# A change to a kernel

A Trainium2 kernel in raw Bass. Each change is traced through the code before it is run; then its result is given, and at the end why.

## The inputs

From the reference program:

~~~python
kernel_name = 'mk_conv_attn_hybrid_d2_conv_nchw512_r4_3dd836'
~~~

The reference program's inputs, by name, type and shape:

~~~text
x: float32 [8, 128, 32, 32]
L0_conv_pre_g: float32 [128]
L0_conv_pre_b: float32 [128]
L0_conv_norm_g: float32 [128]
L0_conv_norm_b: float32 [128]
L0_conv_post_g: float32 [128]
L0_conv_post_b: float32 [128]
L0_conv_pos_emb: float32 [1, 128, 32, 32]
L0_conv_wq: float32 [128, 128]
L0_conv_wk: float32 [128, 128]
L0_conv_wv: float32 [128, 128]
L0_conv_wq0: float32 [64, 128]
L0_conv_wq1: float32 [64, 128]
L0_conv_wk0: float32 [64, 128]
L0_conv_wk1: float32 [64, 128]
L0_conv_wv0: float32 [64, 128]
L0_conv_wv1: float32 [64, 128]
L0_conv_sa_w1: float32 [16, 128, 1, 1]
L0_conv_sa_b1: float32 [16]
L0_conv_sa_w2: float32 [16, 16, 3, 3]
L0_conv_sa_b2: float32 [16]
L0_conv_sa_w3: float32 [1, 16, 1, 1]
L0_conv_sa_b3: float32 [1]
L0_conv_ff_w1: float32 [128, 256]
L0_conv_ff_b1: float32 [128]
L0_conv_ff_w2: float32 [128, 128]
L0_conv_ff_b2: float32 [128]
L0_conv_out_w: float32 [128, 128]
L0_conv_out_b: float32 [128]
L1_attn_w_qkv: float32 [128, 384]
L1_ffn_gate_w: float32 [128, 8]
L1_ffn_gate_b: float32 [8]
L1_ffn_w1: float32 [8, 128, 512]
L1_ffn_b1: float32 [8, 512]
L1_ffn_w2: float32 [8, 512, 128]
L1_ffn_b2: float32 [8, 128]
~~~

## The kernel

This version passes the check below. Parts that the changes do not touch are left out, as marked.

~~~python
from contextlib import ExitStack
import concourse.bass as bass
from concourse import mybir
F32 = mybir.dt.float32
BF16 = mybir.dt.bfloat16
U32 = mybir.dt.uint32
I32 = mybir.dt.int32
ACT = mybir.ActivationFunctionType
ALU = mybir.AluOpType
AX = mybir.AxisListType
P = 128
S = 1024
HALF = 512
NT = S // P
NH = 8
HD = P // NH
GH = 4
RUNS = (3, 2, 1)
PIECES = sum(RUNS)
ROWS = PIECES * HD
NE = 8
# ... lines 22 to 24 left out
MULTI = 2
MD = 64
STEPS = 16
TILES = 2 * S // P + NE - 1
GROUP = 4
GROUPS = -(-TILES // GROUP)
WBUFS = 8
VW = HD + 1
ROUTES = 2 * NT
EPS_GN, EPS_LN = 1e-6, 1e-5
SC = 0
OB = 4
SM = 5
MX = 6
# ... lines 39 to 42 left out
HEAD_BLOCKS = NH * NT * 2
ALL_BLOCKS = HEAD_BLOCKS + MULTI * NT * 2
UNIT = HEAD_BLOCKS // 4
A_FRONT = 56
# ... lines 47 to 65 stand in the diff
LAST_TILES = {0: ["tg0", "tg1"], 5: ["tg2"], 9: ["tg3"], 13: ["tg4"], 17: ["tg5"]}
LAST_RESULT = {0: ["res0", "res1"]}
SLOTS = TILES + 2
UNDER_EXPERTS = SLOT_PAIRS * (SLOTS - PAIR_SLOT)
def blocks_at(n, at, steps, first, end):
# ... lines 71 to 80 left out
def unit_of(j):
    return j // UNIT
def block_of(j):
# ... lines 84 to 97 stand in the diff
    return not name.startswith(("turn_b", "res", "pre", "norm"))
def for_last_norm(name):
    return name.startswith(LAST_NORM)
class Windows:
    def __init__(self, start={}, conv={}, parts={}, expert={}, token={}):
        self.conv, self.parts, self.expert, self.token = conv, parts, expert, token
# ... lines 104 to 106 left out
def build(nc, x, pos, wts, vecs, sa1, sa2, sa3, w1, b1, w2, b2, gw, gb, iota, out):
    NB = x.shape[0]
    ctx = ExitStack()
    with ctx:
        def sb(name, shape, dt=F32):
            return ctx.enter_context(nc.sbuf_tensor(name, shape, dt))
        def sem(name):
            return ctx.enter_context(nc.semaphore(name))
        ps = ctx.enter_context(nc.psum_tensor("ps", [P, 8, HALF], F32))
# ... lines 116 to 126 left out
        def w(name):
            return wt[:, WEIGHTS.index(name), :]
# ... lines 129 to 134 left out
        xh = sb("xh", [P, S])
        xe = sb("xe", [P, S])
        gated = sb("gated", [P, S])
        omul = gated
        ta = sb("ta", [P, S])
        tb = sb("tb", [P, S])
# ... lines 141 to 144 left out
        rem = ta
        ks = sb("ks", [ROWS + 3, 3, GH, S], BF16)
        qs = sb("qs", [ROWS + 3, 3, GH, S], BF16)
# ... lines 148 to 157 stand in the diff
        b1t = sb("b1t", [P, TILES, NC])
        keysum = sb("keysum", [P, MULTI, HALF])
        even = sb("even", [P, 1])
        k_even = sb("k_even", [P, S], BF16)
        rows_x = [prob[:, 0, 2 + k, :] for k in range(2)]
# ... lines 163 to 180 stand in the diff
        gs = sb("gs", [P, 2])
        vn = sb("vn", [P, NT])
# ... lines 183 to 186 left out
        orec = sb("orec", [P, 4, GH])
# ... lines 188 to 212 left out
        tile_at = sb("tile_at", [P, TILES, NE])
        gate = sb("gate", [P, NT, NE])
        esum = sb("esum", [P, NT])
# ... lines 216 to 223 stand in the diff
        int_used, rows_cleared = sem("int_used"), sem("rows_cleared")
        x_in = sem("x_in")
        small_full, small_free = sem("small_full"), sem("small_free")
        dve_chain = sem("dve_chain")
        parts_out = [[sem("k_out_a"), sem("q_out_a")], [sem("k_out_b"), sem("q_out_b")]]
        spread = [[sem("spread_a0"), sem("spread_a1")], [sem("spread_b0"), sem("spread_b1")]]
        blocks_ready, blocks_used, max_ready, rows_split, rows_out, rows_in = (
            {f: sem(f"{n}_{f}") for f in FAMILIES}
# ... lines 232 to 239 stand in the diff
        rows_loaded, y_stored = ([sem(f"{n}{k}") for k in range(2)] for n in ("rows_loaded", "y_stored"))
        done = {name: sem(name) for name in (
# ... lines 242 to 248 stand in the diff
            "b1t", "k_even", "slots", "gates", "gate_t", "gate_k", "weighted", "combined")}
        warmed = sem("warmed")
        out_done = sem("out_done")
        cleared = range(x_in.num, out_done.num + 1)
        def cols(h):
            return slice(h * HALF, (h + 1) * HALF)
        def two(ap):
            return ap.rearrange("p (a s) -> p a s", a=2)
        def pair(rows=P):
# ... lines 258 to 265 left out
        with nc.Block() as block:
            @block.sync
            def _(sp):
# ... lines 269 to 282 left out
            def _(pool):
                pool.memset(ks[ROWS:ROWS + 3, 1:3, :, :], 1.0).then_inc(pool_set, 1)
                pool.wait_ge(pool_set, 1)
                pool.memset(va[1][:, :, :], 1.0).then_inc(pool_set, 1)
                pool.memset(oatt[:, :, :], 1.0).then_inc(pool_set, 1)
# ... lines 288 to 292 left out
                pool.iota(int_a[:, :], [[P, TILES], [0, NE]], base=0, channel_multiplier=0).then_inc(pool_set, 1)
                pool.wait_ge(pool_set, 7)
            @block.vector
            def _(dve):
                dve.memset(conv_in[:, :, :], 0.0).then_inc(consts_set, 1)
# ... lines 298 to 304 stand in the diff
                dve.memset(both[:, :, :], 0.0).then_inc(consts_set, 1)
                dve.memset(run_a[:, :, :], 0.0).then_inc(consts_set, 1)
                dve.memset(run_b[:, :, :], 0.0).then_inc(consts_set, 1)
                dve.tensor_scalar(step_e[:, :, :], iow[:, :, :], float(P), None, ALU.mult).then_inc(consts_set, 1)
# ... lines 309 to 311 left out
                dve.tensor_scalar(tri_e[:, :, :].rearrange("p a b -> p (a b)"), int_a[:, 0:NE * NE], 0.0, float(P),
                                  ALU.is_gt, ALU.mult).then_inc(int_used, 1)
# ... lines 314 to 317 left out
                dve.memset(stripes[:, :, 0:HD], 1.0).then_inc(consts_set, 1)
                dve.memset(stripes[:, :, HD:2 * HD], 0.0).then_inc(consts_set, 1)
                dve.wait_ge(consts_set, 15)
# ... lines 321 to 327 stand in the diff
                sp.dma_start(parts_dram[a, i], parts[:, i, :, :]).then_inc(parts_out[a][i], 16)
            def spread_group(a, i, g):
                sp.wait_ge(parts_out[a][i], 16)
                for run, count in enumerate(RUNS):
                    first = sum(RUNS[0:run])
                    for j in range(count):
                        dst = (ks, qs)[i][HD * (first + j):HD * (first + j + 1), slot_of(a, g), :, :]
                        src = parts_dram[a, i, :, (j, run)[i], :].rearrange("(h two d) s -> two d h s", two=2, d=HD)
                        sp.dma_start(dst, src[g]).then_inc(spread[a][g], 16)
            def spread_max(f, u):
# ... lines 338 to 363 stand in the diff
                for j, src in enumerate((w1, w2)):
                    sp.dma_start(expert_bufs[k][:, j, :], src[:, bass.ds(e, 1), :].rearrange("p a c -> p (a c)")
                                 ).then_inc(weights_ready[k], 16)
            def load_rows(g):
                if g >= 2:
                    sp.wait_ge(small_full, small[f"tg{g - 2}"])
                elif conv:
                    sp.wait_ge(pv_done[0], 2 * STEPS)
# ... lines 372 to 380 left out
            if conv:
                spread_max("a1", 1)
# ... lines 383 to 399 stand in the diff
                    if i in (12, 16, 20):
                        store_rows(i // GROUP - 3)
# ... lines 402 to 407 left out
            if token:
                sp.wait_ge(pv_done[0], 2 * STEPS)
# ... lines 410 to 517 left out
        def tensor_program(pe, conv, experts, token, front, small):
            def start_small(name):
                if small[name] > 1:
                    pe.wait_ge(small_free, small[name] - 1)
            def max_block(f, j):
                a, first, _, _ = FAMILIES[f]
# ... lines 524 to 526 left out
                if (f, j) == ("a0", 0):
                    pe.wait_ge(spread[0][0], 16 * 2 * PIECES)
                    if token:
                        pe.wait_ge(blocks_used["b"], HEAD_BLOCKS)
                if f == "b" and j == B_EARLY:
# ... lines 532 to 548 stand in the diff
                tile = unit_of(j) * NT // 2 + t
                if d == 0:
                    pe.wait_ge(done["k_even"], 1)
                    pe.wait_ge(done["q1_b"], 1)
                    pe.wait_ge(blocks_used["a1"], ALL_BLOCKS - A_FRONT)
                if d == 1:
                    pe.wait_ge(small_free, small["vB"])
                if d == UNDER_EXPERTS + 1:
                    pe.wait_ge(gelu_done, NC * TILES)
                elif d == UNDER_EXPERTS + 2:
                    pe.wait_ge(y_used, GROUPS)
                elif d > UNDER_EXPERTS + 2:
                    pe.wait_ge(blocks_used["b"], 2 * (d - 2))
                elif d >= 2:
                    pe.wait_ge(blocks_used["b"], 2 * (d - 1))
                for i in range(2):
                    rows = slice(32 * (h + i), 32 * (h + i + 1))
                    pe.matmul(early_banks(d)[:, i, :], parts[rows, 1, 0, tile * P:(tile + 1) * P],
                              k_even[rows, cols(k)], start=True, stop=True).then_inc(blocks_ready["b"], 1)
            def transposes(bank, src, count=4, rows=P):
                for t in range(count):
                    mm = pe.transpose(ps[0:rows, bank, t * P:(t + 1) * P], src(t), w("ident"))
                return mm
            def half_product(weight, src, h, m=P):
                return pe.matmul(ps[0:m, SM, :], weight, src[:, cols(h)], start=True, stop=True)
# ... lines 574 to 577 left out
            def small_product(name):
                start_small(name)
                if name.startswith("turn"):
                    _, f, u = name.split("_")
# ... lines 582 to 584 left out
                elif name.startswith("tra"):
                    f = int(name[3:])
                    pe.wait_ge(o_taken[0], f + 1)
                    mm = transposes(SM, lambda t: oatt[:, f, t * P:(t + 1) * P])
# ... lines 589 to 604 stand in the diff
                elif name in ("kA0", "kA1", "qA0", "qA1"):
                    pe.wait_ge(done["xh_a"], 1)
                    mm = half_product(w("w" + name[0]), xh, int(name[2]))
# ... lines 608 to 622 left out
                                       start=(dy == 0), stop=(dy == 2))
                elif name in ("c30", "c31"):
# ... lines 625 to 633 stand in the diff
                elif name.startswith("trn"):
                    h = int(name[3:])
# ... lines 636 to 667 left out
                                       start=True, stop=True)
                elif name == "ff1":
# ... lines 670 to 675 stand in the diff
                    mm = pair_product(w("ff2"), tb)
                elif name == "outp":
                    pe.wait_ge(done["ff2"], 1)
# ... lines 679 to 737 left out
            if experts:
                for n in range(2 * STEPS):
                    attention_step(0, n, conv_blocks(n) if conv else [], conv)
# ... lines 741 to 748 stand in the diff
                            pe.wait_ge(mexp_done, n - 1)
# ... lines 750 to 778 stand in the diff
            def hidden(i):
                k, g = i % WBUFS, i // GROUP
                pe.wait_ge(weights_ready[k], 32 * (i // WBUFS + 1))
                pe.wait_ge(small_free, small[f"tg{g}"])
                if i >= 2:
                    pe.wait_ge(gelu_done, NC * (i - 1))
                elif conv:
                    pe.wait_ge(mexp_done, STEPS)
# ... lines 787 to 800 left out
            if experts:
                for s in range(SLOTS):
# ... lines 803 to 805 left out
                    if 1 <= s <= TILES:
                        hidden(s - 1)
                    if 2 <= s <= TILES + 1:
# ... lines 809 to 816 stand in the diff
                            early_pair(SLOT_PAIRS * (s - PAIR_SLOT) + i)
                if token:
                    for d in range(UNDER_EXPERTS, B_EARLY // 2):
                        early_pair(d)
                        if d == EARLY_TURN:
                            small_product("turn_b_0")
                if not token:
                    for name in small.token.get(0, ()):
                        small_product(name)
            if front and not token:
                small_product("pre")
# ... lines 828 to 835 left out
        def scalar_program(act, conv, experts, token, front, small):
            def half(dst, src, bias):
                act.activation(dst, src, ACT.Identity, bias=bias, scale=0.5).then_inc(small_free, 1)
            def read_small(dst, src, name, event, func=ACT.Copy, free=False, **kw):
                act.wait_ge(small_full, small[name])
                ins = act.activation(dst, src, func, **kw)
                if free or event:
                    ins.then_inc(small_free if free else done[event], 1)
            def small_product(name):
# ... lines 845 to 859 left out
                elif name in ("vA0", "vA1"):
                    h = int(name[2])
                    read_small(v_cols[0][:, 4 * h:4 * h + 4, :, 0:HD],
                               ps[:, SM, :].rearrange("p (t h d) -> p t h d", t=4, h=NH), name, "", free=True)
                elif name in ("vm0", "vm1"):
# ... lines 865 to 881 stand in the diff
                    read_small(xe[:, cols(int(name[3:]))], ps[:, SM, :], name, "", free=True)
                elif name.startswith("tg"):
                    g = int(name[2:])
                    n = min(GROUP, TILES - GROUP * g) * P
                    if g >= 2:
# ... lines 887 to 892 stand in the diff
                elif name == "outp":
                    read_small(two(tb[:, :]), pair(), name, "outp", ACT.Identity, bias=v("out_b"))
                elif name == "tr_x":
# ... lines 896 to 901 left out
            def second_part_b(name):
                i = "kq".index(name[0])
                act.wait_ge(done[f"{name[0]}_rem_b"], 1)
                act.activation(parts[:, i, 1, :], rem[:, :], ACT.Copy).then_inc(done[f"{name[0]}2_b"], 1)
# ... lines 906 to 912 left out
            def exps(a, n):
                if n >= 3:
                    act.wait_ge(pv_done[a], n - 2)
                for pr in range(2):
                    act.wait_ge(scores_ready[a], 2 * n + pr + 1)
                    act.activation(prob[:, n % 3, 2 * pr:2 * pr + 2, :], ps[:, SC + 2 * pr:SC + 2 * pr + 2, :], ACT.Exp,
                                   scale=HD ** -0.5).then_inc(exp_done[a], 1)
# ... lines 920 to 930 left out
            if conv:
                take_output(0, 3)
                for n in range(STEPS):
# ... lines 934 to 937 left out
                    act.activation(prob[:, n % 3, 0:2, :], ps[:, SC + 2 * (n % 2):SC + 2 * (n % 2) + 2, :], ACT.Exp,
                                   scale=MD ** -0.5).then_inc(mexp_done, 1)
# ... lines 940 to 984 left out
        def vector_program(dve, conv, experts, token, front, small):
# ... lines 986 to 995 left out
            def link(ins):
                note(ins)
                reduce_next()
                sync()
            def read_small(name):
                dve.wait_ge(small_full, small[name])
            def freed(name):
                reduce_next()
                dve.wait_ge(small_free, small[name])
# ... lines 1005 to 1047 left out
            def close_unit(f, j):
                u = unit_of(j)
                dve.wait_ge(blocks_used[f], j - FAMILIES[f][1] + 1)
                dve.tensor_reduce(negmax[:, u, :], blockmax[:, u, :, :], AX.X, ALU.max, negate=True
# ... lines 1052 to 1061 stand in the diff
                j = 2 * d
                h, t, k = block_of(j)
                cells = blockmax[:, unit_of(j), :, k].rearrange("p (h t) -> p h t", h=GH)
                dve.wait_ge(blocks_ready["b"], j + 2)
                dve.tensor_reduce(cells[:, h:h + 2, t], early_banks(d), AX.X, ALU.max
                                  ).then_inc(blocks_used["b"], 2)
                if (j + 1) % UNIT == UNIT - 1:
                    close_unit("b", j + 1)
            def split_max(name):
                _, f, u = name.split("_")
                u = int(u)
# ... lines 1073 to 1083 stand in the diff
                link(dve.tensor_copy(row[:, 0, :], src))
                dve.tensor_tensor(rowrem[:, :], src, row[:, 0, :], ALU.subtract).then_inc(small_free, 1)
                freed(name)
                link(dve.tensor_copy(row[:, 1, :], rowrem[:, :]))
                dve.tensor_tensor(row[:, 2, :], rowrem[:, :], row[:, 1, :], ALU.subtract).then_inc(rows_split[f], 1)
                reduce_next()
                dve.wait_ge(rows_split[f], n)
# ... lines 1091 to 1097 left out
            def small_product(name):
# ... lines 1099 to 1118 left out
                elif name.startswith("tra"):
                    g, q = h // 2, h % 2
                    read_small(name)
                    o = ps[:, SM, :].rearrange("p (t j r) -> p t j r", t=4, r=2 * HD)
                    link(dve.reciprocal(orec[:, :, :], o[:, :, :, HD]))
                    oview = by_head(tok, q, g)
# ... lines 1125 to 1141 stand in the diff
                    i = "kq".index(name[0])
                    dve.wait_ge(done[f"{name[0]}1_a"], h + 1)
                    if i == 1:
                        dve.wait_ge(done["k3_a"], h + 1)
                    dve.tensor_tensor(rem[:, cols(h)], ps[:, SM, :], parts[:, i, 0, cols(h)], ALU.subtract
                                      ).then_inc(small_free, 1)
                    freed(name)
                    dve.sem_inc(done[f"{name[0]}_rem_a"], 1)
                elif name in ("c20", "c21"):
                    dve.wait_ge(done["tanh2"], h + 1)
                    dve.wait_ge(small_free, small[name])
# ... lines 1153 to 1164 stand in the diff
                    o = ps[:, SM, :].rearrange("p (t j r) -> p t j r", t=4, r=2 * HD)
                    link(dve.reciprocal(orec[:, :, :], o[:, :, :, HD]))
                    oview = rec[:, 0:4 * GH * HD].rearrange("p (t j d) -> p t j d", t=4, d=HD)
                    dve.tensor_tensor(oview, o[:, :, :, 0:HD], orec[:, :, :].unsqueeze(3).to_broadcast([P, 4, GH, HD]),
                                      ALU.mult).then_inc(small_free, 1)
                    freed(name)
                    link(dve.tensor_tensor(by_head(toke, q, g), by_head(tok, q, g), oview, ALU.add))
                elif name == "logits":
                    read_small(name)
                    dve.tensor_tensor(logit[:, :, :], ps[:, SM, 0:NT * NE].rearrange("p (t e) -> p t e", t=NT),
                                      gbw[:, :, :], ALU.add).then_inc(small_free, 1)
# ... lines 1176 to 1265 left out
            def slots():
                read_small("slots")
                cells = ps[:, SM, 0:NT * NE].rearrange("p (t e) -> p t e", t=NT)
# ... lines 1269 to 1280 left out
                dve.tensor_copy(slot_u[:, :, :], slot_f[:, :, :]).then_inc(done["slots"], 1)
# ... lines 1282 to 1295 left out
            def take_rows(g):
                n = min(GROUP, TILES - GROUP * g) * P
                dve.wait_ge(y_ready, min(GROUP * (g + 1), TILES))
                if g >= 2:
                    dve.wait_ge(y_stored[g % 2], 16 * (g // 2))
                dve.tensor_copy(rows_y[g % 2][:, 0:n], ps[:, SC + 2 + g % 2, 0:n]).then_inc(y_used, 1)
# ... lines 1302 to 1310 left out
            def start_xh():
                group_coefs("norm")
                dve.tensor_scalar(xh[:, :], x1[:, :], ca[:, :], cb[:, :], ALU.mult, ALU.add
# ... lines 1314 to 1322 stand in the diff
                for name in names:
                    small_product(name)
# ... lines 1325 to 1333 left out
                    late = list(names[-1:])
            if conv:
# ... lines 1336 to 1356 stand in the diff
                    if s >= GROUP + 2 and (s - 2) % GROUP == 0 and s < TILES:
                        take_rows((s - 2) // GROUP - 1)
# ... lines 1359 to 1389 left out
        def run_block(img, conv, experts, token, front, small):
            with nc.Block(no_gpsimd_drain=True) as block:
                @block.sync
                def _(sp):
                    sync_program(sp, img, conv, experts, token, front, small)
                @block.gpsimd
                def _(pool):
                    pool_program(pool, conv, experts, token, front, small)
                @block.tensor
                def _(pe):
                    tensor_program(pe, conv, experts, token, front, small)
                @block.scalar
                def _(act):
                    scalar_program(act, conv, experts, token, front, small)
                @block.vector
                def _(dve):
# ... lines 1406 to 1413 left out
def kernel(**inputs):
# ... lines 1415 to 1423 left out
    ff1 = L0["ff_w1"].T
# ... lines 1425 to 1476 left out
~~~

## The check

Each version is built for the chip and then run in the instruction-level simulator with its race detector on. The run must end, and the outputs must be finite and agree with the reference within bounds. A version can fail by a data race, a semaphore race, a deadlock, NaN or inf, wrong values, a read of memory that it has not written, or a refusal by the build. The simulator fills memory that was never written with NaN and refuses most reads of bytes that still belong to an earlier tile.

## Change 1, to the kernel above

~~~diff
--- before.py
+++ after.py
@@ -47,19 +47,18 @@
 B_EARLY = 56
 FAMILIES = {"a0": (0, 0, A_FRONT, 0), "a1": (0, A_FRONT, ALL_BLOCKS, 1), "b": (1, 0, HEAD_BLOCKS, 0)}
 START_WINDOW = {0: ["pre"], 1: ["norm"]}
-CONV_WINDOW = {0: ["tro0"], 1: ["tro1", "km00"], 2: ["tro2", "km01"], 3: ["turn_a1_1", "tro3", "qm00"], 4: ["qm01"],
-               5: ["km10"], 6: ["trn0"], 7: ["trn1", "km11"], 8: ["logits", "qm10"], 9: ["tra0"], 10: ["qm11"],
-               11: ["turn_a1_2"], 12: ["slots"], 17: ["tra1"], 19: ["turn_a1_3", "trg0"], 20: ["trg1"], 22: ["b20"],
-               23: ["b21"], 25: ["tra2"], 27: ["turn_a1_4"]}
+CONV_WINDOW = {0: ["tro0"], 1: ["tro1", "km0"], 2: ["tro2", "km1"], 3: ["turn_a1_1", "tro3", "qm0"], 4: ["qm1"],
+               6: ["trn0"], 7: ["trn1"], 8: ["logits"], 9: ["tra0"], 11: ["turn_a1_2"], 12: ["slots"], 17: ["tra1"],
+               19: ["turn_a1_3", "trg0"], 20: ["trg1"], 22: ["b20"], 23: ["b21"], 25: ["tra2"], 27: ["turn_a1_4"]}
 CONV_EXTRA = {4: ["stats_e"], 5: ["norm_e"], 10: ["routes"], 14: ["gates"]}
-PARTS_WINDOW = {2: ["tra3"], 4: ["tob0"], 6: ["tob1"], 10: ["mtr0"], 12: ["mtb0"], 13: ["tg0"], 15: ["tg1"]}
-EXPERT_WINDOW = {0: ["mtr1"], 1: ["mtb1"], 2: ["ff1"], 4: ["ff2"], 5: ["tg2", "outp"], 7: ["post"], 9: ["tg3"],
-                 10: ["tr_x"], 13: ["tg4"], 14: ["tr_nb"], 15: ["kB"], 16: ["tg5", "qB"], 17: ["vB"], 25: ["turn_b_0"]}
+PARTS_WINDOW = {2: ["tra3"], 4: ["tob0"], 6: ["tob1"], 12: ["tg0"], 14: ["tg1"]}
+EXPERT_WINDOW = {1: ["ff1"], 3: ["ff2"], 4: ["tg2", "outp"], 6: ["post"], 8: ["tg3"], 9: ["tr_x"], 12: ["tg4"],
+                 13: ["tr_nb"], 14: ["kB"], 15: ["tg5", "qB"], 16: ["vB"], 25: ["turn_b_0"]}
 TOKEN_WINDOW = {1: ["pre"], 3: ["turn_b_1"], 4: ["norm"], 6: ["kA0"], 7: ["kA1"], 8: ["qA0"], 9: ["qA1"], 10: ["vA0"],
                 11: ["turn_b_2"], 12: ["vA1"], 13: ["c10"], 14: ["c11"], 15: ["vm0"], 17: ["res0", "vm1"],
                 18: ["res1"], 20: ["turn_b_3", "c20"], 21: ["c21"], 23: ["c30"], 25: ["c31"], 28: ["turn_a0_0"]}
 TOKEN_EXTRA = {0: ["start_pre"], 2: ["start_x1"], 5: ["start_xh"]}
-PAIR_SLOT = 17
+PAIR_SLOT = 16
 SLOT_PAIRS = 2
 EARLY_TURN = 18
 LAST_NORM = ("tro", "trn", "logits", "slots", "trg", "b2")
@@ -84,14 +83,14 @@
     r = j % UNIT
     if j < HEAD_BLOCKS:
         return r % GH, r // (2 * GH), r // GH % 2
-    return r // (2 * NT), r // 2 % NT, r % 2
+    return r % 2, r // 4, r // 2 % 2
 def cell_of(j):
     h, t, _ = block_of(j)
     return h * (NT // 2 if j < HEAD_BLOCKS else NT) + t
 def slot_of(a, g):
     return ((2, 0), (0, 1))[a][g]
 def adds_through(n):
-    return n // NT * (NT - 1) + max(1, n % NT)
+    return n // NT * (NT - 2) + min(NT - 2, max(1, n % NT))
 def only(table, keep):
     return {n: kept for n, names in table.items() if (kept := [x for x in names if keep(x)])}
 def for_front(name):
@@ -148,10 +147,13 @@
         va = [sb("va_a", [P, NT, NH * VW + HD]), sb("va_b", [P, NT, NH * VW + HD])]
         v_cols = [t[:, :, 0:NH * VW].rearrange("p t (h d) -> p t h d", d=VW) for t in va]
         vm = sb("vm", [P, NT, P])
-        km = sb("km", [MD + 1, MULTI, S])
-        qm = sb("qm", [P, MULTI, S])
+        km = sb("km", [P, S])
+        routed = sb("routed", [P, 2, NT, P])
+        qm = routed[:, 0, :, :].rearrange("p t c -> p (t c)")
+        mrow = sb("mrow", [P, S], BF16)
+        one_b = sb("one_b", [P, P], BF16)
         shared = [sb("shared0", [P, 2, HALF]), sb("shared1", [P, 2, HALF])]
-        kmh, qmh = (t[:, :, :].bitcast(BF16) for t in shared)
+        kmh, qmh = (shared[0][:, i, :].bitcast(BF16) for i in range(2))
         prob = sb("prob", [P, 3, 4, HALF])
         halves = xe[:, :].rearrange("p (j c) -> p j c", j=2)
         b1w = sb("b1w", [P, NE, NC])
@@ -163,18 +165,16 @@
         cols_x = [prob[:, 1, 2 + k, :] for k in range(2)]
         hid = [prob[:, 2, 2 + k, :] for k in range(2)]
         rows_y = [prob[:, 2, k, :] for k in range(2)]
-        routed = qm[:, :, :].rearrange("p k (t c) -> p k t c", t=NT)
         oatt = sb("oatt", [P, 4, HALF])
-        expert_bufs = [halves, shared[0][:, :, :], shared[1][:, :, :], oatt[:, 2:4, :],
-                       prob[:, 0, 0:2, :], prob[:, 1, 0:2, :]] + [
-            qm[:, k, :].rearrange("p (j c) -> p j c", j=2) for k in range(2)]
+        routed_w = [routed[:, k, :, :].rearrange("p t c -> p (t c)").rearrange("p (j c) -> p j c", j=2) for k in range(2)]
+        expert_bufs = [halves, shared[1][:, :, :], routed_w[1], shared[0][:, :, :], oatt[:, 2:4, :],
+                       prob[:, 0, 0:2, :], prob[:, 1, 0:2, :], routed_w[0]]
         rec = tb[:, HALF:S]
         tok = sb("tok", [P, NT, P])
         toke = sb("toke", [P, NT, P])
         blockmax = sb("blockmax", [P, 5, 2 * NT, 2])
         negmax = sb("negmax", [P, 5, 2 * NT])
         maxrow = sb("maxrow", [2 * NT, 2, 3, P], BF16)
-        maxrow_m = sb("maxrow_m", [2 * NT, P])
         rowrem = sb("rowrem", [2 * NT, P])
         st = sb("st", [P, NT, 6])
         mv = sb("mv", [P, NT, 2])
@@ -216,8 +216,7 @@
         erec = sb("erec", [P, NT])
         lnt = ta[:, :].rearrange("p (t c) -> p t c", t=NT)
         parts_dram = nc.dram_tensor("parts_dram", (2, 2, P, 3, S), BF16, kind="Internal").ap()
-        maxrow_dram = nc.dram_tensor("maxrow_dram", (2, 4, 3, 2 * NT, P), BF16, kind="Internal").ap()
-        maxrow_m_dram = nc.dram_tensor("maxrow_m_dram", (MULTI * NT, P), F32, kind="Internal").ap()
+        maxrow_dram = nc.dram_tensor("maxrow_dram", (2, 5, 3, 2 * NT, P), BF16, kind="Internal").ap()
         x_dram = nc.dram_tensor("x_dram", (TILES * P, P), F32, kind="Internal").ap()
         y_dram = nc.dram_tensor("y_dram", (TILES * P, P), F32, kind="Internal").ap()
         weights_in, consts_set, pool_set = sem("weights_in"), sem("consts_set"), sem("pool_set")
@@ -232,8 +231,8 @@
             for n in ("blocks_ready", "blocks_used", "max_ready", "rows_split", "rows_out", "rows_in"))
         scores_ready, exp_done, pv_done, o_taken = (
             [sem(f"{n}_a"), sem(f"{n}_b")] for n in ("scores_ready", "exp_done", "pv_done", "o_taken"))
-        ms_ready, mexp_done, mpv_done, mo_taken, keys_added, msum_done = (
-            sem("ms_ready"), sem("mexp_done"), sem("mpv_done"), sem("mo_taken"), sem("keys_added"), sem("msum_done"))
+        ms_ready, mexp_done, mpv_done, mo_taken, keys_added = (
+            sem("ms_ready"), sem("mexp_done"), sem("mpv_done"), sem("mo_taken"), sem("keys_added"))
         weights_ready = [sem(f"weights_ready{k}") for k in range(WBUFS)]
         hid_ready, gelu_done, y_ready, y_used = sem("hid_ready"), sem("gelu_done"), sem("y_ready"), sem("y_used")
         rows_scattered, rows_gathered = sem("rows_scattered"), sem("rows_gathered")
@@ -242,7 +241,7 @@
             "pre_stats", "pre_var", "pre_rstd", "x1", "norm_stats", "norm_var", "norm_rstd", "xh_a",
             "k1_a", "k_rem_a", "k2_a", "k3_a", "q1_a", "q_rem_a", "q2_a", "q3_a",
             "tanh1", "conv_in", "tanh2", "conv2", "conv_in_dx", "gated",
-            "qmh", "tanh_ff", "ff_act", "ff2", "outp", "post_stats", "post_var", "post_rstd",
+            "tanh_ff", "ff_act", "ff2", "outp", "post_stats", "post_var", "post_rstd",
             "xr", "tok", "ln_var_b", "ln_rstd_b", "ln_b", "xh_b",
             "k1_b", "k_rem_b", "k2_b", "k3_b", "q1_b", "q_rem_b", "q2_b", "q3_b", "v_b",
             "ln_var_e", "ln_rstd_e", "ln_e", "xe", "gate_diff", "gate_exp", "routes", "tile_e",
@@ -298,7 +297,7 @@
                 dve.memset(low[:, :], 0.0).then_inc(consts_set, 1)
                 dve.memset(ks[ROWS:ROWS + 3, 0:1, :, :], 1.0).then_inc(consts_set, 1)
                 dve.memset(va[0][:, :, :], 1.0).then_inc(consts_set, 1)
-                dve.memset(km[MD:MD + 1, :, :], 1.0).then_inc(consts_set, 1)
+                dve.memset(one_b[:, :], 1.0).then_inc(consts_set, 1)
                 dve.wait_ge(weights_in, 16 * 11)
                 for i, name in enumerate(("ff_b1", "sa_b1", "sa_b2", "sa_b3")):
                     dve.tensor_scalar(half_b[:, i:i + 1], v(name), 0.5, None, ALU.mult).then_inc(consts_set, 1)
@@ -321,7 +320,9 @@
                 dve.tensor_tensor(ta[:, P:2 * P], ta[:, 0:P], w("ident"), ALU.mult).then_inc(consts_set, 1)
                 dve.wait_ge(consts_set, 16)
                 dve.tensor_reduce(even[:, :], ta[:, P:2 * P], AX.X, ALU.add).then_inc(consts_set, 1)
-                dve.wait_ge(consts_set, 17)
+                dve.tensor_copy(w("wkm0")[:, MD:P], w("wkm1")[:, MD:P]).then_inc(consts_set, 1)
+                dve.tensor_copy(w("wqm0")[:, MD:P], w("wqm1")[:, MD:P]).then_inc(consts_set, 1)
+                dve.wait_ge(consts_set, 19)
         def sync_program(sp, img, conv, experts, token, front, small):
             def spread_parts(a, i):
                 sp.wait_ge(done[f"{'kq'[i]}3_{'ab'[a]}"], 2 if a == 0 else 1)
@@ -338,26 +339,25 @@
                 a, _, _, first = FAMILIES[f]
                 n = u - first + 1
                 sp.wait_ge(rows_split[f], n)
+                sp.dma_start(maxrow_dram[a, u].rearrange("r c s -> c r s"), maxrow[:, u % 2, :, :]).then_inc(rows_out[f], 16)
+                sp.wait_ge(rows_out[f], 16 * n)
                 if u < 4:
-                    sp.dma_start(maxrow_dram[a, u].rearrange("r c s -> c r s"), maxrow[:, u % 2, :, :]
-                                 ).then_inc(rows_out[f], 16)
-                    sp.wait_ge(rows_out[f], 16 * n)
                     sp.dma_start(qs[ROWS:ROWS + 3, slot_of(a, u // 2), :, cols(u % 2)],
                                  maxrow_dram[a, u].rearrange("r (h t) s -> r h (t s)", h=GH)).then_inc(rows_in[f], 16)
                 else:
-                    sp.dma_start(maxrow_m_dram, maxrow_m[:, :]).then_inc(rows_out[f], 16)
-                    sp.wait_ge(rows_out[f], 16 * n)
-                    sp.dma_start(qm[MD:MD + 1, :, :].rearrange("a m s -> a (m s)"),
-                                 maxrow_m_dram.rearrange("(a t) s -> a (t s)", a=1)).then_inc(rows_in[f], 16)
+                    for m in range(MULTI):
+                        sp.dma_start(mrow[MD * m:MD * m + 3, :],
+                                     maxrow_dram[a, u, :, m * NT:(m + 1) * NT, :].rearrange("r t s -> r (t s)")
+                                     ).then_inc(rows_in[f], 16)
             def fetch(i):
                 k = i % WBUFS
-                if i in (1, 2) and conv:
+                if i == 3 and conv:
                     sp.wait_ge(blocks_used["a1"], ALL_BLOCKS - A_FRONT)
-                elif i == 3 and conv:
+                elif i == 4 and conv:
                     sp.wait_ge(small_full, small["tra3"])
-                elif 4 <= i < WBUFS and conv:
+                elif 5 <= i < WBUFS and conv:
                     sp.wait_ge(mpv_done, STEPS)
-                    sp.wait_ge(keys_added, 2 * (NT - 1))
+                    sp.wait_ge(keys_added, 2 * (NT - 2))
                 if i >= WBUFS:
                     sp.wait_ge(y_ready, i - WBUFS + 1)
                 e = sp.value_load(tile_e[0:1, i:i + 1], min_val=0, max_val=NE - 1)
@@ -383,17 +383,17 @@
                 spread_max("a1", 2)
             if experts:
                 sp.wait_ge(done["tile_e"], 1)
-                fetch(0)
+                for i in range(3):
+                    fetch(i)
             if conv:
                 spread_max("a1", 3)
                 spread_max("a1", 4)
             if experts:
-                fetch(1)
-                fetch(2)
+                fetch(3)
                 sp.wait_ge(rows_scattered, 16 * ROUTES)
                 load_rows(0)
                 load_rows(1)
-                for i in range(3, TILES):
+                for i in range(4, TILES):
                     fetch(i)
                     if i in (7, 8):
                         load_rows(i - 5)
@@ -532,17 +532,25 @@
                     pe.wait_ge(spread[1][0], 16 * 2 * PIECES)
                 if f == "b" and j == 2 * UNIT:
                     pe.wait_ge(spread[1][1], 16 * 2 * PIECES)
-                if u == 4 and (t, k) == (0, 0):
-                    pe.wait_ge(small_free, small[f"km{h}1"])
-                    pe.wait_ge(small_free, small[f"qm{h}1"])
+                if u == 4:
+                    if h == 0:
+                        multi_pair(j)
+                    return
                 if n >= 2:
                     pe.wait_ge(blocks_used[f], n - 1)
-                if u < 4:
-                    slot, tile = slot_of(a, u // 2), u % 2 * NT // 2 + t
-                    lhs, rhs = qs[0:ROWS, slot, h, tile * P:(tile + 1) * P], ks[0:ROWS, slot, h, cols(k)]
-                else:
-                    lhs, rhs = qmh[:, h, t * P:(t + 1) * P], kmh[:, h, cols(k)]
-                pe.matmul(ps[:, MX + n % 2, :], lhs, rhs, start=True, stop=True).then_inc(blocks_ready[f], 1)
+                slot, tile = slot_of(a, u // 2), u % 2 * NT // 2 + t
+                pe.matmul(ps[:, MX + n % 2, :], qs[0:ROWS, slot, h, tile * P:(tile + 1) * P],
+                          ks[0:ROWS, slot, h, cols(k)], start=True, stop=True).then_inc(blocks_ready[f], 1)
+            def multi_pair(j):
+                _, t, k = block_of(j)
+                if j == HEAD_BLOCKS:
+                    pe.wait_ge(small_free, small["km1"])
+                    pe.wait_ge(small_free, small["qm1"])
+                pe.wait_ge(blocks_used["a1"], j - A_FRONT)
+                for m in range(MULTI):
+                    rows = slice(MD * m, MD * (m + 1))
+                    pe.matmul(ps[:, MX + m, :], qmh[rows, t * P:(t + 1) * P], kmh[rows, cols(k)],
+                              start=True, stop=True).then_inc(blocks_ready["a1"], 1)
             def early_pair(d):
                 j = 2 * d
                 h, t, k = block_of(j)
@@ -589,16 +597,6 @@
                 elif name.startswith("tob"):
                     q = int(name[3:])
                     mm = transposes(SM, lambda t: tok[:, 4 * q + t, :])
-                elif name.startswith("mtr"):
-                    q = int(name[3:])
-                    pe.wait_ge(mo_taken, 2 * (q + 1))
-                    for t in range(4):
-                        pe.transpose(ps[:, MX + q, t * MD:(t + 1) * MD], tb[0:MD, HALF + t * P:HALF + (t + 1) * P],
-                                     w("ident")[0:MD, 0:MD])
-                    mm = transposes(SM, lambda t: tb[:, t * P:(t + 1) * P])
-                elif name.startswith("mtb"):
-                    q = int(name[3:])
-                    mm = transposes(SM, lambda t: ta[:, (4 * q + t) * P:(4 * q + t + 1) * P])
                 elif name in ("pre", "norm", "post"):
                     pe.wait_ge(done[f"{name}_stats"], 1)
                     mm = pe.matmul(ps[:, SM, 0:2], w("group"), mv[:, 0, :], start=True, stop=True)
@@ -625,9 +623,9 @@
                     pe.wait_ge(done["conv2"], 1 + int(name[2]))
                     mm = half_product(sa3w[:, :], conv2, int(name[2]))
                 elif name.startswith("km"):
-                    mm = half_product(w(f"wkm{name[2]}"), xh, int(name[3]))
+                    mm = half_product(w("wkm0"), xh, int(name[2]))
                 elif name.startswith("qm"):
-                    mm = half_product(w(f"wqm{name[2]}"), gated, int(name[3]))
+                    mm = half_product(w("wqm0"), gated, int(name[2]))
                 elif name.startswith("tro"):
                     f = int(name[3:])
                     mm = transposes(SM, lambda t: oatt[:, f, t * P:(t + 1) * P])
@@ -670,6 +668,7 @@
                     for q in range(2):
                         bank = ps[:, pair_bank(q), :]
                         pe.matmul(bank, w("ffa"), oatt[:, q, :], start=True, stop=False)
+                        pe.wait_ge(mo_taken, q + 1)
                         mm = pe.matmul(bank, w("ffb"), omul[:, cols(q)], start=False, stop=True)
                 elif name == "ff2":
                     pe.wait_ge(done["ff_act"], 1)
@@ -741,8 +740,8 @@
                     for name in small.conv.get(n, ()):
                         small_product(name)
             if conv:
-                pe.wait_ge(rows_in["a1"], 16 * 4)
-                for n in range(STEPS + 2):
+                pe.wait_ge(rows_in["a1"], 16 * (3 + MULTI))
+                for n in range(STEPS + 1):
                     if n < STEPS:
                         q, t = n // NT, n % NT
                         if n >= 2:
@@ -750,29 +749,36 @@
                         else:
                             pe.wait_ge(exp_done[0], 4 * STEPS)
                         for m in range(MULTI):
-                            mm = pe.matmul(ps[:, SC + 2 * (n % 2) + m, :], km[:, m, t * P:(t + 1) * P],
-                                           qm[0:MD + 1, m, cols(q)], start=True, stop=True)
+                            rows = slice(MD * m, MD * (m + 1))
+                            pe.matmul(ps[:, SC + 2 * (n % 2) + m, :], km[rows, t * P:(t + 1) * P], qm[rows, cols(q)],
+                                      start=True, stop=False)
+                        for m in range(MULTI):
+                            rows = slice(MD * m, MD * m + 3)
+                            mm = pe.matmul(ps[:, SC + 2 * (n % 2) + m, :], one_b[rows, :], mrow[rows, cols(q)],
+                                           start=False, stop=True)
                         mm.then_inc(ms_ready, 1)
                     if n == 0:
                         weigh_values(0, 2 * STEPS - 1)
-                    if n in (NT + 1, STEPS + 1):
-                        q = n // NT - 1
-                        pe.wait_ge(keys_added, (NT - 1) * (q + 1))
-                        for m in range(MULTI):
-                            mm = pe.matmul(ps[32 * m:32 * (m + 1), MX + q, :], w("ones")[:, 0:32], keysum[:, m, :],
-                                           start=True, stop=True)
-                        mm.then_inc(msum_done, 1)
-                    if 1 <= n <= STEPS:
+                    else:
                         q, t = (n - 1) // NT, (n - 1) % NT
+                        tile = prob[:, (n - 1) % 3, :, :]
                         if n == 1:
                             pe.wait_ge(o_taken[0], 4)
                             pe.wait_ge(blocks_used["a1"], ALL_BLOCKS - A_FRONT)
-                        if n == NT + 1:
-                            pe.wait_ge(mo_taken, 1)
                         pe.wait_ge(mexp_done, n)
                         for m in range(MULTI):
-                            mm = pe.matmul(ps[MD * m:MD * (m + 1), OB, :], vm[:, t, MD * m:MD * (m + 1)],
-                                           prob[:, (n - 1) % 3, m, :], start=(t == 0), stop=(t == NT - 1))
+                            mm = pe.matmul(ps[MD * m:MD * (m + 1), (OB, MX + 1)[q], :], vm[:, t, MD * m:MD * (m + 1)],
+                                           tile[:, m, :], start=(t == 0), stop=(t == NT - 1))
+                        if t == NT - 1:
+                            pe.wait_ge(keys_added, (NT - 2) * (q + 1))
+                            if q == 1:
+                                pe.wait_ge(mo_taken, 1)
+                            for m in range(MULTI):
+                                pe.matmul(ps[MD * m:MD * (m + 1), MX, :], w("ones")[:, 0:MD], keysum[:, m, :],
+                                          start=True, stop=False)
+                            for m in range(MULTI):
+                                mm = pe.matmul(ps[MD * m:MD * (m + 1), MX, :], w("ones")[:, 0:MD], tile[:, m, :],
+                                               start=False, stop=True)
                         mm.then_inc(mpv_done, 1)
                     for name in small.parts.get(n, ()):
                         small_product(name)
@@ -809,8 +815,6 @@
                         expert_out(s - 2)
                     if conv:
                         for name in small.expert.get(s, ()):
-                            if name == "ff1":
-                                pe.wait_ge(mo_taken, 4)
                             small_product(name)
                     if token and s >= PAIR_SLOT:
                         for i in range(SLOT_PAIRS):
@@ -865,17 +869,15 @@
                     h = int(name[2])
                     read_small(vm[:, 4 * h:4 * h + 4, :].rearrange("p t c -> p (t c)"), ps[:, SM, :], name, "", free=True)
                 elif name.startswith("km"):
-                    m, h = int(name[2]), int(name[3])
-                    read_small(km[0:MD, m, cols(h)], ps[0:MD, SM, :], name, "")
-                    act.activation(kmh[:, m, cols(h)], ps[:, SM, :], ACT.Copy).then_inc(small_free, 1)
+                    h = int(name[2])
+                    read_small(km[:, cols(h)], ps[:, SM, :], name, "")
+                    act.activation(kmh[:, cols(h)], ps[:, SM, :], ACT.Copy).then_inc(small_free, 1)
                 elif name.startswith("qm"):
-                    m, h = int(name[2]), int(name[3])
-                    read_small(qm[0:MD, m, cols(h)], ps[0:MD, SM, :], name, "", scale=0.5)
-                    act.activation(qmh[:, m, cols(h)], ps[:, SM, :], ACT.Copy, scale=0.5).then_inc(done["qmh"], 1)
+                    h = int(name[2])
+                    read_small(qm[:, cols(h)], ps[:, SM, :], name, "", scale=0.5)
+                    act.activation(qmh[:, cols(h)], ps[:, SM, :], ACT.Copy, scale=0.5).then_inc(small_free, 1)
                 elif name.startswith("tob"):
                     read_small(oatt[:, int(name[3:]), :], ps[:, SM, :], name, "", free=True)
-                elif name.startswith("mtb"):
-                    read_small(omul[:, cols(int(name[3:]))], ps[:, SM, :], name, "", free=True)
                 elif name.startswith("trn"):
                     read_small(xe[:, cols(int(name[3:]))], ps[:, SM, :], name, "xe")
                 elif name.startswith("res"):
@@ -887,6 +889,7 @@
                         act.wait_ge(hid_ready, GROUP * (g - 1))
                     read_small(cols_x[g % 2][:, 0:n], ps[:, SM, 0:n], name, "", free=True)
                 elif name == "ff1":
+                    act.wait_ge(rows_scattered, 16 * ROUTES)
                     read_small(two(ta[:, :]), pair(), name, "tanh_ff", ACT.Tanh, bias=half_b[:, 0:1], scale=0.5)
                 elif name == "ff2":
                     read_small(two(ta[:, :]), pair(), name, "ff2", ACT.Identity, bias=v("ff_b2"))
@@ -1052,10 +1055,16 @@
                                   ).then_inc(max_ready[f], 1)
             def reduce_block(f, j):
                 n = j - FAMILIES[f][1]
-                _, _, k = block_of(j)
-                dve.wait_ge(blocks_ready[f], n + 1)
-                dve.tensor_reduce(blockmax[:, unit_of(j), cell_of(j), k:k + 1], ps[:, MX + n % 2, :], AX.X, ALU.max
-                                  ).then_inc(blocks_used[f], 1)
+                h, t, k = block_of(j)
+                if j >= HEAD_BLOCKS:
+                    if h == 0:
+                        cells = blockmax[:, 4, :, k].rearrange("p (m t) -> p m t", m=MULTI)
+                        dve.wait_ge(blocks_ready[f], n + 2)
+                        dve.tensor_reduce(cells[:, :, t], ps[:, MX:MX + 2, :], AX.X, ALU.max).then_inc(blocks_used[f], 2)
+                else:
+                    dve.wait_ge(blocks_ready[f], n + 1)
+                    dve.tensor_reduce(blockmax[:, unit_of(j), cell_of(j), k:k + 1], ps[:, MX + n % 2, :], AX.X, ALU.max
+                                      ).then_inc(blocks_used[f], 1)
                 if j % UNIT == UNIT - 1:
                     close_unit(f, j)
             def reduce_pair(d):
@@ -1073,11 +1082,6 @@
                 n = u - FAMILIES[f][3] + 1
                 read_small(name)
                 src = ps[0:2 * NT, SM, 0:P]
-                if u == 4:
-                    dve.tensor_copy(maxrow_m[:, :], src).then_inc(small_free, 1)
-                    freed(name)
-                    dve.sem_inc(rows_split[f], 1)
-                    return
                 if n >= 3:
                     dve.wait_ge(rows_out[f], 16 * (n - 2))
                 row = maxrow[:, u % 2, :, :]
@@ -1125,17 +1129,6 @@
                     dve.tensor_tensor(oview, o[:, :, :, 0:HD], orec[:, :, :].unsqueeze(3).to_broadcast([P, 4, GH, HD]),
                                       ALU.mult).then_inc(small_free, 1)
                     freed(name)
-                elif name.startswith("mtr"):
-                    read_small(name)
-                    sums = ps[:, MX + h, 0:4 * MD].rearrange("p (t m r) -> p t m r", t=4, m=MULTI)
-                    link(dve.reciprocal(orec[:, :, 0:MULTI], sums[:, :, :, 0]))
-                    if h == 0:
-                        dve.wait_ge(rows_scattered, 16 * ROUTES)
-                    dve.tensor_tensor(ta[:, cols(h)].rearrange("p (t m d) -> p t m d", t=4, m=MULTI),
-                                      ps[:, SM, :].rearrange("p (t m d) -> p t m d", t=4, m=MULTI),
-                                      orec[:, :, 0:MULTI].unsqueeze(3).to_broadcast([P, 4, MULTI, MD]),
-                                      ALU.mult).then_inc(small_free, 1)
-                    freed(name)
                 elif name in ("pre", "norm"):
                     group_var(name)
                 elif name in ("kA0", "kA1", "qA0", "qA1"):
@@ -1153,12 +1146,6 @@
                     dve.scalar_tensor_tensor(out=conv2[0:HD, cols(h)], in0=ta[0:HD, cols(h)], scalar=1.0,
                                              in1=tb[0:HD, cols(h)], op0=ALU.add, op1=ALU.mult
                                              ).then_inc(done["conv2"], 1)
-                elif name.startswith("qm"):
-                    m = int(name[2])
-                    dve.wait_ge(done["qmh"], 2 * m + h + 1)
-                    dve.scalar_tensor_tensor(out=qmh[MD:P, m, cols(h)], in0=ps[MD:P, SM, :], scalar=0.5,
-                                             in1=qmh[MD:P, m, cols(h)], op0=ALU.mult, op1=ALU.subtract
-                                             ).then_inc(small_free, 1)
                 elif name.startswith("tro"):
                     g, q = h // 2, h % 2
                     read_small(name)
@@ -1314,9 +1301,8 @@
                                   ).then_inc(done["xh_a"], 1)
             def take_multi(q):
                 dve.wait_ge(mpv_done, NT * (q + 1))
-                dve.tensor_copy(tb[:, cols(0)], ps[:, OB, :]).then_inc(mo_taken, 1)
-                dve.wait_ge(msum_done, q + 1)
-                dve.tensor_copy(tb[0:MD, cols(1)], ps[0:MD, MX + q, :]).then_inc(mo_taken, 1)
+                link(dve.reciprocal(rec[:, :], ps[:, MX, :]))
+                dve.tensor_tensor(omul[:, cols(q)], ps[:, (OB, MX + 1)[q], :], rec[:, :], ALU.mult).then_inc(mo_taken, 1)
             def attention_step(blocks, names, now):
                 blocks_left.extend(blocks)
                 reduce_next()
@@ -1336,21 +1322,19 @@
                 small_product("tra3")
                 for n in range(STEPS):
                     q, t = n // NT, n % NT
-                    if t == 0:
-                        if q == 1:
-                            take_multi(0)
+                    if t in (0, NT - 1):
                         continue
-                    dve.wait_ge(mexp_done, n + 1)
                     if t == 1:
                         if q == 0:
                             dve.wait_ge(done["b1t"], 1)
+                        else:
+                            take_multi(0)
                         first = prob[:, (n - 1) % 3, 0:MULTI, :]
                     else:
                         dve.wait_ge(keys_added, adds_through(n) - 1)
                         first = keysum[:, :, :]
+                    dve.wait_ge(mexp_done, n + 1)
                     dve.tensor_tensor(keysum[:, :, :], first, prob[:, n % 3, 0:MULTI, :], ALU.add).then_inc(keys_added, 1)
-                    if n == NT + 4:
-                        small_product("mtr0")
                 take_multi(1)
             if experts:
                 for s in range(SLOTS):
~~~

### Trace

1. Hunks, in order.
   - Window tables: `km0/km1/qm0/qm1` replace eight products. `mtr*` and `mtb*` go, `tg*` and `ff*` move one earlier, and `PAIR_SLOT` is 16.
   - `block_of` for unit 4 and `adds_through`.
   - SBUF: `km` [P,S], `routed` with `qm` as its half 0, `mrow`, `one_b`, `kmh`/`qmh` both in `shared[0]`, `expert_bufs` reordered, `maxrow_m` gone.
   - DRAM: `maxrow_dram` with 5 units. Semaphores `msum_done` and `qmh` gone.
   - Constants: `one_b` memset and two weight copies, wait 19.
   - SP: `spread_max`, `fetch`, order of fetches.
   - PE: `multi_pair`, products, `ff1`, multi-head loop.
   - ACT: `km`/`qm`, `ff1` wait. DVE: paired reduction, `take_multi`, key sums, removed branches.

2. Weights. The old `qm` branch formed rows MD:P of `qmh` as 0.5*ps minus the rounded copy, so the upper columns of each `wqm` repeated its head. Copying `wkm1[:, MD:P]` into `wkm0[:, MD:P]` therefore puts head 0 on rows 0..63 and head 1 on rows 64..127. The copies follow `wait_ge(weights_in, 16 * 11)`. The `one_b` memset takes the place of the `km` memset in the count, and 17 plus two copies is 19. The constants agree.

3. SBUF. `km` shrinks by 4 KiB and `maxrow_m` by 0.5 KiB. `mrow` adds 2 KiB and `one_b` 0.25 KiB, while `routed` equals the old `qm`. Space falls. `shared[0][:, i, :]` is 512 fp32, so its BF16 view has 1024 columns, matching `cols(1)`.

4. Unit 4 blocks. For j=128, r=0: (h,t,k)=(0,0,0). For j=129, h=1. For j=130, k=1. For j=132, t=1. For j=158, t=7, k=1.
   PE at j=128 waits `blocks_used` >= 72, so all earlier blocks are reduced, then writes banks 6 and 7 and adds 2. DVE with n=72 waits 74, reduces [P,2,512] into `cells[:, :, t]` of shape [P,2], and adds 2. At j=158 PE waits 102, and the reduction brings 104. At j=159 `close_unit` waits 159-56+1=104.
   Could the single buffering deadlock against small products? The old j waited n-1, which required block j-2 to be reduced. From j=130 on, reducing pair j-2 now also counts j-1, so the new wait asks for the same DVE instruction. It closes.

5. Who orders `kmh`/`qmh`? ACT's last copy of each product raises `small_free`, and `multi_pair` waits for `km1` and `qm1`. The old DVE increment for `qm` is removed together with its branch, so each product still gives one increment.

6. Maximum rows. DVE now splits u=4 like the others, with n=4 and wait `rows_out` 32, which frees slot 0 from u=2. SP stores [3,16,128]; for m it loads 3 rows of 8*128=1024 into partitions 64m..64m+2. The increments are 3*16+2*16=80, and PE waits `16 * (3 + MULTI)` = 80. Cell order m*NT+t matches. Two DMAs share a semaphore, but only their full total is awaited.

7. Scores. Bank 2(n%2)+m gets a K=64 fp32 matmul with start=True, then K=3 bf16 with start=False. Both operands of the second are bf16, with equal start partitions 0 or 64. Each bank holds one group, and its two matmuls share the first row strip. The three bf16 parts sum to the negated maximum. Dropping the q remainder changes only a shift common to numerator and denominator. Finite and equivalent.

8. Key sums. DVE adds at t=1..6. For n=1 the wait is on `b1t` only, then `mexp_done` 2. For n=2 it waits `keys_added` 1, and for n=6 it waits 5. For n=9 `take_multi(0)` comes first, for n=10 it waits 7, and at n=14 the count ends at 12.
   `adds_through` gives 1 at t=0, 6 at t=6 and 7. Tile 7 goes through PE. PE iteration 8 waits 6 additions, multiplies `keysum` and tile 7 by ones into bank 6, then increments `mpv_done` to 8. Those sums fill 64 partitions per head in separate quadrants, so the start flags do not clear each other.

9. Is `keysum` overwritten too early at n=9? `take_multi(0)` waits `mpv_done` 8, behind the sum matmul. For tile 7 in prob slot 1, its next writer is exp 10. ACT's wait for multi-head exps is left out; the PE read is now part of the same numbered `mpv_done` event as the value product, so a wait covering that also covers this.

10. Banks: q=0 values use 4, q=1 values use 7, sums use 6. Bank 7 is free after `blocks_used` 104. At q=1's end PE waits `mo_taken` 1 before rewriting 6. DVE's multiply has one PSUM input and one SBUF input, and `link` orders the reciprocal. The second reciprocal overwrites `rec` only after `mpv_done` 16, which follows PE's `mo_taken` 1 wait.

11. `omul` aliases `gated`. The `qm` products read it long before `mpv_done` 8, and TensorE completes matmuls in order. Its row layout 64m+d equals what the two removed transpositions yielded.

12. `ff1`. Old code waited `mo_taken` 4 before the whole product. Now q=1's `ffa` matmul into `pair_bank(1)` precedes `wait_ge(mo_taken, 2)`. Does that bank equal 6 or 7, which `take_multi(1)` may still be reading? `hidden(0)` waits `mexp_done`, weights and `tg0`, none of which order DVE. The definition of `pair_bank` is left out. With banks 4 and 5 it is safe, since bank 4 was released by `mo_taken` 1; with 6 or 7 it would be a race. The printed lines do not establish the latter. The data read is ordered: `omul` is read after `mo_taken` q+1, and `oatt` follows `tob` through `small_free`. ACT's `ta` write now waits `rows_scattered`, replacing the removed DVE wait.

13. Fetches. i=0,1,2 use `xe`, `shared[1]` and `routed` half 1, none of which the printed conv code touches after `tile_e`. i=3 uses `shared[0]` after all 104 blocks. i=4 uses `oatt[:,2:4]` after `tra3`. i=5,6,7 use prob and `qm` after `mpv_done` 16 and `keys_added` 12. All counts are reached. Issuing fetches 1 and 2 before `spread_max` 3 adds no circular wait, since neither waits on it.

14. Earlier `tg0` at n=12 uses prob columns 2..3, disjoint from the multi-head columns 0..1, after `load_rows`'s `pv_done` wait. Early pairs at slot 16 come after `vB` in the same slot. Pair 0 waits `q1_b` and `k_even`, and pair 1 waits `small_free` for `vB`. The `ff1` chain puts both after `mo_taken` 2.

15. Weighing. No printed line yields a certain fault; counts, layouts and buffer lifetimes agree. The riskiest new access is the early `ffa` matmul for q=1, whose bank is unseen. For the printed accesses, `wait_ge(mo_taken, q + 1)` closes the `omul` read and `wait_ge(mo_taken, 1)` the sum bank. The forecast is a pass, with a PSUM race as the main alternative.

Verdict before the run: it passes the check (chance of passing: 70 in 100).

### Result

The version deadlocked.

~~~text
DeadlockException: Deadlock detected!
simulate(): machine quiescent with 5 timeline(s) still parked — deadlock:
  Core 0: PE waits for ACT, ACT waits for PE.
  The program has branches, so an instruction said to be still to come may never run.
  Core 0: PE is stuck at I-2437 (EventSemaphore, just before kernel.py:584): small_free (Sem107) is 38 and must be >= 39. ACT I-3357 (Activation, kernel.py:874) adds 1 on each pass of its loop, and ACT is stuck in that loop at I-3713; 83 more instructions would add to it.
  Core 0: ACT is stuck at I-3713 (EventSemaphore, just before kernel.py:845): hid_ready (Sem156) is 15 and must be >= 16. PE I-2200 (Matmult, kernel.py:794) adds 1 on each pass of its loop, and PE is stuck in that loop at I-2437; 45 more instructions would add to it.
  Core 0: SP is stuck at I-1084 (TensorLoad, kernel.py:363): y_ready (Sem158) is 14 and must be >= 15. PE I-2219 (Matmult, kernel.py:803) adds 1 on each pass of its loop, and PE is stuck in that loop at I-2437; 45 more instructions would add to it.
  Core 0: DVE is stuck at I-4501 (EventSemaphore, just before kernel.py:1215): q1_b (Sem205) is 0 and must be >= 1. ACT I-3716 (Activation, kernel.py:845) would add 1, but comes 2 instructions after I-3713, where ACT is stuck.
  Core 0: PL is stuck at I-1263 (EventSemaphore, just before kernel.py:456): y_stored0 (Sem164) is 32 and must be >= 48. SP I-919 (DMACopy, kernel.py:379) adds 16 on each pass of its loop, and SP is stuck in that loop at I-1084; 5 more instructions would add to it.
~~~

## Trying a fix

PE waits for `small_free` 39, and ACT for `hid_ready` 16. That 16 is `GROUP * (g - 1)` for `tg5`: ACT may overwrite `cols_x[1]` only after `hidden(15)`. PE issues `hidden(s - 1)` in slot s, so `hid_ready` is 15 in slot 15. Change 1 put `tg5` and `qB` into slot 15. PE transposes `tg5`, then `start_small("qB")` needs the free that ACT gives only after `hidden(15)`, issued by PE in slot 16. SP, with `y_ready` 14, DVE at `q1_b` and Pool are stuck behind this cycle. A repair can put `tg5` at slot 16 or later, yet before `hidden(20)` in slot 21. Slot 16 before `vB` keeps `kB`, `qB`, `vB` and `PAIR_SLOT` in place. `tg2`, `tg3`, `tg4` at 4, 8, 12 need 4, 8, 12, already issued there.

~~~diff
--- before.py
+++ after.py
@@ -54,5 +54,5 @@
 PARTS_WINDOW = {2: ["tra3"], 4: ["tob0"], 6: ["tob1"], 12: ["tg0"], 14: ["tg1"]}
 EXPERT_WINDOW = {1: ["ff1"], 3: ["ff2"], 4: ["tg2", "outp"], 6: ["post"], 8: ["tg3"], 9: ["tr_x"], 12: ["tg4"],
-                 13: ["tr_nb"], 14: ["kB"], 15: ["tg5", "qB"], 16: ["vB"], 25: ["turn_b_0"]}
+                 13: ["tr_nb"], 14: ["kB"], 15: ["qB"], 16: ["tg5", "vB"], 25: ["turn_b_0"]}
 TOKEN_WINDOW = {1: ["pre"], 3: ["turn_b_1"], 4: ["norm"], 6: ["kA0"], 7: ["kA1"], 8: ["qA0"], 9: ["qA1"], 10: ["vA0"],
                 11: ["turn_b_2"], 12: ["vA1"], 13: ["c10"], 14: ["c11"], 15: ["vm0"], 17: ["res0", "vm1"],
~~~

In slot 16 PE issues `hidden(15)` before `tg5`, so `hid_ready` reaches 16 and ACT can free the bank for `vB`. The number of small products is unchanged, and `tg5` still precedes `hidden(20)`. `vB` stays last in its slot. The remaining risk is the early pairs from slot 16 on, which the deadlock may have hidden. A pass is likelier than not. Chance of passing: 83 in 100.

The patched version failed with a data race.

~~~text
PsumBankConflict: PSUM bank conflict (core 0): PE WRITE(ps) and the earlier DVE READ(ps) both use PSUM bank 5, partitions 0-31, and nothing orders them: the earlier instruction is DVE instruction #408 and engine PE is only synchronized with DVE instructions through #407. Two engines may not access one 2048-byte PSUM bank within the same 32-partition quadrant at the same time, reads included and whether or not their bytes overlap (here partitions 0-127 on DVE and 0-15 on PE): the bank is one single-ported RAM per partition and the hardware does not arbitrate. On trn2 the NEFF runs to completion and NRT reports TRAINIUM_NC_ERROR_TYPE_PSUM_COLLISION (NRT_EXEC_COMPLETED_WITH_ERR, code 1004), a colliding read can return corrupted data and a colliding Activation or DVE write is mostly dropped; measured for every pairing of a PE write, an Activation read or write and a DVE read or write in one block, clean across quadrants and across banks. Order the two with a semaphore wait, or put them on different banks. (neuron-cc's scheduler fences such pairs, in a pass concourse does not run; Tile se
~~~

### A second try, on top of the first

The first deadlock is gone, and a bank race that it hid now shows. PE writes bank 5 on partitions 0-15, `2 * NT` rows: likely the transpose of `turn_b_0` into `SM`, since no other small product has 16 rows. Early pairs below `UNDER_EXPERTS` have two buffers, and pair 1 waits for `vB`, so odd pairs there likely use banks 4 and 5. `PAIR_SLOT` 16 raised `UNDER_EXPERTS` from 16 to 18, so odd pair 17 now runs there. `early_pair(18)` waits for `2 * (d - 1)`, 34 blocks: pairs 0 to 16, DVE #407; pair 17 is #408. Before, the last odd pair was 15, which closes unit 0. `EARLY_TURN` stayed 18, so nothing orders the turn. PE must first see `2 * UNDER_EXPERTS`, 36 blocks; a wait there needs no unseen order, unlike a moved turn.

~~~diff
--- before.py
+++ after.py
@@ -824,4 +824,5 @@
                         early_pair(d)
                         if d == EARLY_TURN:
+                            pe.wait_ge(blocks_used["b"], 2 * UNDER_EXPERTS)
                             small_product("turn_b_0")
                 if not token:
~~~

The wait counts the reduction of pair 17, the last pair likely in banks 4 and 5, before `turn_b_0` writes bank 5. DVE can reduce that pair without anything PE issues afterwards, so no cycle arises, and no count or space total changes. Later reductions raise the semaphore in DVE order, which is safe for a wait of this kind. The risk is a further fault behind this one, in the unseen bank table or the next token block. A pass is likelier than not. Chance of passing: 80 in 100.

The patched version passed the check.

The run confirms both mends together; the first hunk alone ran into the bank race, the second was never run without the first, and the patched version was not run on a chip. The patch cures both faults, giving up the earlier `tg5` and the turn's overlap with pair 17's reduction. That odd pairs use banks 4 and 5 was a guess at left-out lines. "no other small product has 16 rows" is false: `src = ps[0:2 * NT, SM, 0:P]` serves every turn; it is the place in the tail, between pairs 18 and 19, that points to `turn_b_0`. "unlike a moved turn" is false for PE: with `EARLY_TURN` 21, the printed `2 * (d - 2)` already waits for 38 blocks.

## Why change 1 failed

A consumer's count must be reached by work that its producer issues before waiting for what that consumer does only behind its own wait for that count. The code's own waits give this; old slot 16 put `tg5` after `hidden(15)`. A chip would hang too (not run): the Trainium skill's page on debugging hangs lists unsatisfiable semaphore waits.

Two engines need order within a PSUM bank and quadrant, by the second message. Previously only pairs through 15 preceded the tail, and unit 0's turn follows that reduction.

The trace in hindsight. Step 14 examined only `tg0` of its family, although step 1 had noted that all `tg*` move. No step put the other slots into `act.wait_ge(hid_ready, GROUP * (g - 1))`. A reader of the printed tables could have done so:

- `tg2` in slot 4 needs 4.
- `tg3` in slot 8 needs 8.
- `tg4` in slot 12 needs 12.
- `tg5` in slot 15 needs 16, while slot 15 ends its hidden products at 15.

The old slots 5, 9 and 13 left one tile of slack; the old slot 16 left none, so a uniform shift by one breaks only `tg5`.

Step 14 also checked early pairs 0 and 1 only. The printed `UNDER_EXPERTS` formula moves with `PAIR_SLOT` while `EARLY_TURN` is a fixed 18, so the turn's place in the tail needed a new look. The bank table is left out, so the printed lines raise that question without settling it.

Step 15's claims that no printed line yields a certain fault and that the counts agree were therefore false: the printed lines show the `tg5` cycle. Step 12 spent its care on a possible bank race at `ff1` that neither failing run reported; the patched version keeps those lines and passes.

To carry over. When a schedule table shifts products between slots, evaluate for every moved entry the semaphore count its consumer waits for against what the producer engine has issued before it next waits for what that consumer does behind that wait, because a uniform shift breaks the entry that had no slack; then recheck each fixed position, such as `EARLY_TURN`, against the bounds that the shift moves.
